# A change to a kernel

A Trainium2 kernel in raw Bass for eight cores. Each change is traced through the code before it is run; then its result is given, and at the end why.

## The inputs

From the reference program:

~~~python
kernel_name = 'mk_prb_d1_jaxref_1024_f81179'
def setup_inputs(seed: int = 0):
    np.random.seed(seed)
    _w = jnp.asarray
    def _L0_attn_setup():
        import jax, jax.numpy as jnp
        import numpy as np
        H = 16
        EPS = 1e-12
        def _l2norm(t):
            n = jnp.sqrt(jnp.sum(t * t, axis=-1, keepdims=True))
            return t / jnp.maximum(n, EPS)
        key = jax.random.key(seed)
        ks = jax.random.split(key, 7)
        B, L, D = (2, 2048, 1024)
        s = 0.02
        return {'x': jax.random.normal(ks[0], (B, L, D), dtype=jnp.float32), 'Wq': jax.random.normal(ks[1], (D, D), dtype=jnp.float32) * s, 'Wk': jax.random.normal(ks[2], (D, D), dtype=jnp.float32) * s, 'Wv': jax.random.normal(ks[3], (D, D), dtype=jnp.float32) * s, 'Wo': jax.random.normal(ks[4], (D, D), dtype=jnp.float32) * s, 'Wb': jax.random.normal(ks[5], (D, H), dtype=jnp.float32) * s, 'bb': jnp.zeros((H,), dtype=jnp.float32)}
    _L0_attn_in = _L0_attn_setup()
    def _L0_ffn_setup():
        import jax, jax.numpy as jnp
        import numpy as np
        MAX_VAL = 100.0
        key = jax.random.key(seed)
        k1, k2, k3 = jax.random.split(key, 3)
        B, S, D_IN, D_OUT = (4, 8192, 1024, 1024)
        x = jax.random.normal(k1, (B, S, D_IN), dtype=jnp.float32)
        weights = jax.random.normal(k2, (D_OUT, D_IN), dtype=jnp.float32)
        scale = jnp.ones((D_OUT,), dtype=jnp.float32)
        bias = jax.random.normal(k3, (D_OUT,), dtype=jnp.float32)
        return {'x': x, 'weights': weights, 'scale': scale, 'bias': bias}
    _L0_ffn_in = _L0_ffn_setup()
    _d = {
        "L0_attn_x": _L0_attn_in["x"],
        "L0_attn_Wq": _L0_attn_in["Wq"],
        "L0_attn_Wk": _L0_attn_in["Wk"],
        "L0_attn_Wv": _L0_attn_in["Wv"],
        "L0_attn_Wo": _L0_attn_in["Wo"],
        "L0_attn_Wb": _L0_attn_in["Wb"],
        "L0_attn_bb": _L0_attn_in["bb"],
        "L0_ffn_weights": _L0_ffn_in["weights"],
        "L0_ffn_scale": _L0_ffn_in["scale"],
        "L0_ffn_bias": _L0_ffn_in["bias"],
    }
    _x0 = _d["L0_attn_x"]
    _d["L0_attn_x"] = jax.random.normal(jax.random.fold_in(jax.random.key(seed), 1), (16, 2048, 1024), dtype=_x0.dtype)
    del _x0
    return _d
~~~

## The kernel

This version passes the check below. Parts that the changes do not touch are left out, as marked.

~~~python
import numpy as np
import concourse.bass as bass
import concourse.mybir as mybir
from concourse.bass_utils import run_bass_kernel_spmd
F32 = mybir.dt.float32
BF16 = mybir.dt.bfloat16
AF = mybir.ActivationFunctionType
ALU = mybir.AluOpType
AX = mybir.AxisListType
D = 1024
H = 16
DH = 64
NT = D // 128
PAIRS = H // 2
TL = 128
LN_EPS = 1e-5
L2_EPS = 1e-12
CLIP = 100.0
LEAD = 4
XS = 4
XNS = 2
XTS = 5
KS = 5
QS = 4
OS = 6
CS = 2
def mixed(t):
    if t <= LEAD:
        return []
    if t < LEAD + 4:
        u = t - LEAD - 1
        return [2 * u, 2 * u + 1]
    return [t - 2]
def bank_tables(ntl):
    number, bank_of, before, latest = {}, {}, {}, {}
    def add(key, bank, name, count):
        number[key] = len(number)
        bank_of[key] = bank
        before[key] = latest.get(bank)
        latest[bank] = (name, count)
    def first(kind, name, t):
        for j in range(2):
            add((kind, t, j), 2 * t + j, name, 2 * t + j + 1)
    rot = [0]
    def turn(key, name, count):
        add(key, rot[0] % 7, name, count)
        rot[0] += 1
    def pair(kind, name, t):
        for j in range(2):
            turn((kind, t, j), name, 2 * t + j + 1)
    add(("x", 0), 4, "x_turned", 1)
    add(("x", 1), 5, "x_turned", 2)
    add(("x", 2), 6, "x_turned", 3)
    add(("x", 3), 7, "x_turned", 4)
# ... lines 55 to 65 left out
    def score(t):
        for i in range(4):
            turn(("s", t, i), "masked", 4 * t + i + 1)
    def context(t):
        for half in range(2):
            turn(("c", t, half), "ctx_ev", 2 * t + half + 1)
    last = ntl - 1
    turn(("b", LEAD), "z_done", 2)
    pair("k", "kh_done", LEAD)
    pair("q", "qh_done", LEAD)
    turn(("v", LEAD, 0), "v_ev", 2 * LEAD + 1)
    turn(("b", LEAD + 1), "z_done", 3)
    turn(("v", LEAD, 1), "v_ev", 2 * LEAD + 2)
    score(0)
    pair("y", "y_ev", LEAD)
    for t in range(LEAD + 1, last):
        a = mixed(t)[-1]
        early = t < LEAD + 4
        s = a if early else t - 1
        score(s)
        context(s - 1)
        pair("k", "kh_done", t)
        pair("q", "qh_done", t)
        turn(("b", t + 1), "z_done", t + 1 - LEAD + 2)
        if early:
            pair("w", "w_add", s - 1)
        pair("v", "v_ev", t)
# ... lines 93 to 96 left out
        pair("w", "w_add", a)
    score(last - 1)
    context(last - 2)
    pair("k", "kh_done", last)
    pair("q", "qh_done", last)
    pair("v", "v_ev", last)
    pair("w", "w_add", last - 2)
# ... lines 104 to 112 left out
def build_program(NB=2, L=2048):
    CH = L // TL
    NTL = NB * CH
    LAST = NTL - 1
    nc = bass.Bass("TRN2", target_bir_lowering=False)
    x_hbm = nc.dram_tensor("x", [NB * L, D], F32, kind="ExternalInput").ap()
    wq_hbm = nc.dram_tensor("wq", [D, D], F32, kind="ExternalInput").ap()
    wk_hbm = nc.dram_tensor("wk", [D, D], F32, kind="ExternalInput").ap()
    wv_hbm = nc.dram_tensor("wv", [D, D], F32, kind="ExternalInput").ap()
    wo_hbm = nc.dram_tensor("wo", [D, D], F32, kind="ExternalInput").ap()
    wb_hbm = nc.dram_tensor("wb", [128, NT * H], F32, kind="ExternalInput").ap()
    bb_hbm = nc.dram_tensor("bb", [1, H], F32, kind="ExternalInput").ap()
    wfT_hbm = nc.dram_tensor("wfT", [D, D], F32, kind="ExternalInput").ap()
    fsc_hbm = nc.dram_tensor("fsc", [1, D], F32, kind="ExternalInput").ap()
    fbi_hbm = nc.dram_tensor("fbi", [1, D], F32, kind="ExternalInput").ap()
    out_hbm = nc.dram_tensor("out", [NB * L, D], F32, kind="ExternalOutput").ap()
    Wq = nc.alloc_sbuf_tensor("Wq", [128, NT * D], BF16)
    Wk = nc.alloc_sbuf_tensor("Wk", [128, NT * D], BF16)
    Wv = nc.alloc_sbuf_tensor("Wv", [128, NT * D], BF16)
    Wo = nc.alloc_sbuf_tensor("Wo", [128, NT * D], BF16)
    Wf = nc.alloc_sbuf_tensor("Wf", [128, NT * D], BF16)
    Wb = nc.alloc_sbuf_tensor("Wb", [128, NT * H], BF16)
    bb = nc.alloc_sbuf_tensor("bb_all", [128, H], F32)
    bias = nc.alloc_sbuf_tensor("bias_all", [128, D], F32)
    scale = nc.alloc_sbuf_tensor("scale_all", [128, D], BF16)
    ident = nc.alloc_sbuf_tensor("ident", [128, TL], BF16)
    mask = nc.alloc_sbuf_tensor("mask", [128, TL], BF16)
    iota = nc.alloc_sbuf_tensor("iota", [128, TL], F32)
    eps = nc.alloc_sbuf_tensor("eps", [128, 1], F32)
    xf = nc.alloc_sbuf_tensor("xf", [128, XS * D], F32)
    xn = nc.alloc_sbuf_tensor("xn", [128, XNS * D], BF16)
    xnT = nc.alloc_sbuf_tensor("xnT", [128, XTS * D], BF16)
    kh = nc.alloc_sbuf_tensor("kh", [128, KS * D], BF16)
    kT = nc.alloc_sbuf_tensor("kT", [128, KS * D], BF16)
    qh = nc.alloc_sbuf_tensor("qh", [128, QS * D], BF16)
    qT = nc.alloc_sbuf_tensor("qT", [128, KS * D], BF16)
    vt = nc.alloc_sbuf_tensor("vt", [128, KS * D], BF16)
    sT = nc.alloc_sbuf_tensor("sT", [128, 2 * D], BF16)
    ctxT = nc.alloc_sbuf_tensor("ctxT", [128, CS * D], BF16)
    Sb = nc.alloc_sbuf_tensor("Sb", [128, 2 * 512], BF16)
    outt = nc.alloc_sbuf_tensor("outt", [128, OS * D], F32)
    sq = nc.alloc_sbuf_tensor("sq", [128, 2 * 512], F32)
    bn = nc.alloc_sbuf_tensor("bn", [128, 12], F32)
    mv = nc.alloc_sbuf_tensor("mv", [128, 4 * 2], F32)
    lnv = nc.alloc_sbuf_tensor("lnv", [128, 4], F32)
    rstd = nc.alloc_sbuf_tensor("rstd", [128, 4], F32)
    nmr = nc.alloc_sbuf_tensor("nmr", [128, 4], F32)
    zb = nc.alloc_sbuf_tensor("zb", [128, LEAD * H], F32)
    ez = nc.alloc_sbuf_tensor("ez", [128, LEAD * H], F32)
    lz = nc.alloc_sbuf_tensor("lz", [128, LEAD * H], F32)
    beta = nc.alloc_sbuf_tensor("beta", [128, LEAD * H], F32)
    ssk = nc.alloc_sbuf_tensor("ssk", [128, 2 * H], F32)
    lnk = nc.alloc_sbuf_tensor("lnk", [128, 2 * H], F32)
    rk = nc.alloc_sbuf_tensor("rk", [128, 2 * H], F32)
    fk = nc.alloc_sbuf_tensor("fk", [128, 2 * H], F32)
    ssq = nc.alloc_sbuf_tensor("ssq", [128, 2 * H], F32)
    lnq = nc.alloc_sbuf_tensor("lnq", [128, 2 * H], F32)
    rq = nc.alloc_sbuf_tensor("rq", [128, 2 * H], F32)
    pS = nc.alloc_psum_tensor("pS", [128, 512], F32)
    pB = [nc.alloc_psum_tensor(f"pB{i}", [128, 512], F32) for i in range(7)]
    banks = [p[:, :] for p in pB] + [pS[:, :]]
    fill, bank_of, before = bank_tables(NTL)
    def new_sem(name):
        return nc.alloc_semaphore(name=name)
# ... lines 177 to 180 left out
    wk_landed = [new_sem(f"wk_landed{i}") for i in range(NT)]
    wq_landed = [new_sem(f"wq_landed{i}") for i in range(NT)]
    wv_landed = [new_sem(f"wv_landed{i}") for i in range(NT)]
    wo_landed = [new_sem(f"wo_landed{i}") for i in range(NT)]
    wf_landed = [new_sem(f"wf_landed{i}") for i in range(NT)]
    wb_landed = new_sem("wb_landed")
    bb_landed = new_sem("bb_landed")
    bias_landed = new_sem("bias_landed")
    scale_landed = new_sem("scale_landed")
    x_added = [new_sem(f"x_added{i}") for i in range(OS)]
    stored = [new_sem(f"stored{i}") for i in range(OS)]
    bank_full = new_sem("bank_full")
# ... lines 193 to 201 left out
    guard_k = new_sem("guard_k")
# ... lines 203 to 213 left out
    sq_done = new_sem("sq_done")
# ... lines 215 to 217 left out
    frees = {n: new_sem(n) for n in ("x_turned", "z_done", "kh_done", "qh_done", "v_ev", "y_ev", "w_add",
                                      "masked", "ctx_ev")}
    def slot(buf, t, n, c0=0, c1=D):
        return buf[:, (t % n) * D + c0:(t % n) * D + c1]
    def turns(t, n, first=0):
        return 16 * len(range(first + (t - first) % n, t + 1, n))
    def bank(key):
        return banks[bank_of[key]]
    def beta_count(t):
        return 1 if t < LEAD else t - LEAD + 2
    def last_in_batch(t):
        return t % CH == CH - 1
    def pe_program(pe):
        def claim(key):
            if before[key] is not None:
                name, count = before[key]
                pe.wait_ge(frees[name], count)
            return bank(key)
        def xnT_ready(t):
            if t < LEAD:
                pe.wait_ge(frees["x_turned"], t + 1)
            else:
                pe.wait_ge(xnT_landed[t % XTS], turns(t, XTS, LEAD))
        def turn_x(t):
            pe.wait_ge(affine, t + 1)
            dst = bank(("x", t)).bitcast(BF16)
            for i in range(NT):
                ins = pe.transpose(dst[:, i * 128:i * 128 + 128], slot(xn, t, XNS, i * 128, i * 128 + 128),
                                   ident[:, :])
            ins.then_inc(bank_full, 1)
        def slices(kind, W, tiles, there=None):
            for di in range(NT):
                if there is not None:
                    there(di)
                for t in tiles:
                    for j in range(2):
                        key = (kind, t, j)
                        if di == 0:
                            claim(key)
                            if j == 0:
                                xnT_ready(t)
                        ins = pe.matmul(bank(key), slot(xnT, t, XTS, di * 128, di * 128 + 128),
                                        W[:, di * D + j * 512:di * D + j * 512 + 512],
                                        start=(di == 0), stop=(di == NT - 1))
                        if di == NT - 1:
                            ins.then_inc(bank_full, 1)
        def value_slice(di):
            if di >= 4 and di - 2 < LEAD:
                turn_x(di - 2)
            pe.wait_ge(wv_landed[di], 16)
        def ffn_slice(di):
            pe.wait_ge(sign_done, di + 1)
        def key_slice(di):
            pe.wait_ge(wk_landed[di], 16)
        def query_slice(di):
            pe.wait_ge(wq_landed[di], 16)
        def first_betas():
            b = claim(("b", 0))
            pe.wait_ge(wb_landed, 16)
            for t in range(LEAD):
                for di in range(NT):
                    ins = pe.matmul(b[:, t * H:(t + 1) * H], slot(xnT, t, XTS, di * 128, di * 128 + 128),
                                    Wb[:, di * H:(di + 1) * H], start=(di == 0), stop=(di == NT - 1))
            ins.then_inc(bank_full, 1)
        def beta_logits(t):
            b = claim(("b", t))
            xnT_ready(t)
            for di in range(NT):
                ins = pe.matmul(b[:, 0:H], slot(xnT, t, XTS, di * 128, di * 128 + 128),
                                Wb[:, di * H:(di + 1) * H], start=(di == 0), stop=(di == NT - 1))
            ins.then_inc(bank_full, 1)
        def project(kind, W, t, j, ahead=None, at=2):
            b = claim((kind, t, j))
            for di in range(NT):
                if di == at and ahead is not None:
                    group_ready(*ahead)
                if di == 6 and ahead is not None:
                    queries_turned(ahead[0])
                ins = pe.matmul(b, slot(xnT, t, XTS, di * 128, di * 128 + 128),
                                W[:, di * D + j * 512:di * D + j * 512 + 512],
                                start=(di == 0), stop=(di == NT - 1))
            ins.then_inc(bank_full, 1)
        def mix_half(t, j, ahead=None):
            b = claim(("w", t, j))
            for c in range(PAIRS):
                p = 2 * (c % 4) + c // 4
                if c == 2 and ahead is not None:
                    group_ready(*ahead)
                if c == 6 and ahead is not None:
                    queries_turned(ahead[0])
                if j == 0 and c % 4 == 0:
                    pe.wait_ge(frees["ctx_ev"], 2 * t + c // 4 + 1)
                if t == 0 and j == 0:
                    pe.wait_ge(wo_landed[p], 16)
                ins = pe.matmul(b, slot(ctxT, t, CS, c * 128, c * 128 + 128),
                                Wo[:, p * D + j * 512:p * D + j * 512 + 512],
                                start=(c == 0), stop=(c == PAIRS - 1))
            ins.then_inc(bank_full, 1)
        def mix(t, ahead=None):
            mix_half(t, 0)
            mix_half(t, 1, ahead)
# ... lines 319 to 332 left out
        def queries_turned(s):
            if s is not None:
                pe.wait_ge(qT_landed[s % KS], turns(s, KS))
        def scores(t):
            for half in range(2):
                into = [bank(("s", t, 2 * half)), bank(("s", t, 2 * half + 1))]
                for i in range(4):
                    c0 = (t % KS) * D + (4 * half + i) * 128
                    for h01 in range(2):
                        rows = slice(64 * h01, 64 * h01 + 64)
                        for k01 in range(2):
                            ins = pe.matmul(into[h01][64 * k01:64 * k01 + 64, i * 128:(i + 1) * 128],
                                            kT[rows, c0 + 64 * k01:c0 + 64 * k01 + 64], qT[rows, c0:c0 + 128],
                                            start=True, stop=True)
                        if i == 3:
                            ins.then_inc(bank_full, 1)
        def context(t):
            first = t % CH == 0
            into = [bank(("c", t, 0)), claim(("c", t, 1))]
            if not first:
                for i in range(4):
                    for half in range(2):
                        p = 2 * i + half
                        for h01 in range(2):
                            head = slice(64 * h01, 64 * h01 + 64)
                            rows = slice(64 * (h01 ^ half), 64 * (h01 ^ half) + 64)
                            s0 = ((t - 1) % 2) * 512 + p * 64
                            c0 = (t % KS) * D + p * 128
                            pe.matmul(into[half][rows, i * 128:(i + 1) * 128], Sb[head, s0:s0 + 64],
                                      qT[head, c0:c0 + 128], start=(i == 0), stop=True, skip_group_check=True)
            for half in range(2):
                for i in range(4):
                    p = 2 * i + half
                    for h01 in range(2):
                        rows = slice(64 * (h01 ^ half), 64 * (h01 ^ half) + 64)
                        v0 = (t % KS) * D + p * 128 + 64 * h01
                        s0 = (p // 4) * D + h01 * 512 + (p % 4) * 128
                        ins = pe.matmul(into[half][rows, i * 128:(i + 1) * 128], vt[:, v0:v0 + 64],
                                        sT[:, s0:s0 + 128], start=(first and i == 0), stop=True, skip_group_check=True)
                ins.then_inc(bank_full, 1)
            if last_in_batch(t):
                return
            for p in range(PAIRS):
                for h01 in range(2):
                    rows = slice(64 * h01, 64 * h01 + 64)
                    c0 = (t % KS) * D + p * 128 + 64 * h01
                    ins = pe.matmul(pS[rows, 64 * p:64 * p + 64], kh[:, c0:c0 + 64], vt[:, c0:c0 + 64],
                                    start=False, stop=True, skip_group_check=True)
            ins.then_inc(state_full, 1)
        pe.wait_ge(ident_done, 1)
        turn_x(0)
        turn_x(1)
# ... lines 385 to 391 left out
        for t in range(2, LEAD):
            project("y", Wf, t, 0)
            project("y", Wf, t, 1)
        slices("k", Wk, (0,), key_slice)
        for t in range(1, LEAD):
            project("k", Wk, t, 0)
            project("k", Wk, t, 1)
        slices("q", Wq, (0,), query_slice)
        for t in range(1, LEAD):
            project("q", Wq, t, 0)
            project("q", Wq, t, 1)
        t = LEAD
        beta_logits(t)
        project("k", Wk, t, 0)
        project("k", Wk, t, 1)
        project("q", Wq, t, 0)
        project("q", Wq, t, 1)
        project("v", Wv, t, 0)
        beta_logits(t + 1)
        project("v", Wv, t, 1, (0, None), at=6)
        scores(0)
        project("y", Wf, t, 0)
        project("y", Wf, t, 1, (1, 0))
        for t in range(LEAD + 1, LEAD + 4):
            u, a = mixed(t)
            scores(a)
            context(u)
            project("k", Wk, t, 0)
            project("k", Wk, t, 1)
            project("q", Wq, t, 0)
            project("q", Wq, t, 1)
            beta_logits(t + 1)
            mix(u)
            project("v", Wv, t, 0)
            project("v", Wv, t, 1, (a + 1, a))
# ... lines 427 to 431 left out
        for t in range(LEAD + 4, LAST):
            scores(t - 1)
            context(t - 2)
            project("k", Wk, t, 0)
            project("k", Wk, t, 1)
            project("q", Wq, t, 0)
            project("q", Wq, t, 1)
            beta_logits(t + 1)
            project("v", Wv, t, 0)
            project("v", Wv, t, 1)
            project("y", Wf, t, 0)
            project("y", Wf, t, 1)
            mix(t - 2, (t, t - 1))
        scores(LAST - 1)
        context(LAST - 2)
        project("k", Wk, LAST, 0)
        project("k", Wk, LAST, 1)
        project("q", Wq, LAST, 0)
        project("q", Wq, LAST, 1)
        project("v", Wv, LAST, 0)
# ... lines 452 to 461 left out
    def act_program(act):
        steps = [0]
        def settle(ins):
            steps[0] += 1
            ins.then_inc(act_step, 1)
            act.wait_ge(act_step, steps[0])
        def rstd_of(t):
            c = t % 4
            act.wait_ge(stats_done, t + 1)
            settle(act.activation(lnv[:, c:c + 1], mv[:, 2 * c + 1:2 * c + 2], AF.Ln, bias=eps[:, :]))
            act.activation(rstd[:, c:c + 1], lnv[:, c:c + 1], AF.Exp, scale=-0.5).then_inc(rstd_done, 1)
        def normalise(t):
            c = t % 4
            act.wait_ge(nmr_done, t - LEAD + 1)
            u = t - XNS
            if u < LEAD:
                act.wait_ge(bank_full, fill[("x", u)] + 1)
            else:
                act.wait_ge(xnT_landed[u % XTS], turns(u, XTS, LEAD))
            act.activation(slot(xn, t, XNS), slot(xf, t, XS), AF.Identity,
                           bias=nmr[:, c:c + 1], scale=rstd[:, c:c + 1]).then_inc(affine, 1)
        def xnT_evac(t):
            act.wait_ge(bank_full, fill[("x", t)] + 1)
            act.copy(slot(xnT, t, XTS), bank(("x", t)).bitcast(BF16)).then_inc(frees["x_turned"], 1)
        def beta_of(t, c0, c1):
            act.wait_ge(frees["z_done"], beta_count(t))
            settle(act.activation(ez[:, c0:c1], zb[:, c0:c1], AF.Exp, scale=-1.0))
            settle(act.activation(lz[:, c0:c1], ez[:, c0:c1], AF.Ln, bias=1.0))
            act.activation(beta[:, c0:c1], lz[:, c0:c1], AF.Exp, scale=-1.0).then_inc(beta_done, 1)
        def square(key, n):
            act.wait_ge(bank_full, fill[key] + 1)
            if n >= 2:
                act.wait_ge(sum_done, n - 1)
            act.activation(sq[:, (n % 2) * 512:(n % 2 + 1) * 512], bank(key), AF.Square).then_inc(sq_done, 1)
        def rk_of(t):
            c = slice((t % 2) * H, (t % 2 + 1) * H)
            act.wait_ge(guard_k, t + 1)
            settle(act.activation(lnk[:, c], ssk[:, c], AF.Ln))
            act.activation(rk[:, c], lnk[:, c], AF.Exp, scale=-0.5).then_inc(rk_done, 1)
        def rq_of(t):
            c = slice((t % 2) * H, (t % 2 + 1) * H)
            act.wait_ge(guard_q, t + 1)
            settle(act.activation(lnq[:, c], ssq[:, c], AF.Ln))
            act.activation(rq[:, c], lnq[:, c], AF.Exp, scale=-0.5).then_inc(rq_done, 1)
        def v_evac(t, j):
            key = ("v", t, j)
            act.wait_ge(bank_full, fill[key] + 1)
            act.copy(slot(vt, t, KS, j * 512, j * 512 + 512), bank(key)).then_inc(frees["v_ev"], 1)
        def ctx_evac(t, half):
            key = ("c", t, half)
            act.wait_ge(bank_full, fill[key] + 1)
            act.copy(slot(ctxT, t, CS, half * 512, half * 512 + 512), bank(key)).then_inc(frees["ctx_ev"], 1)
        def spad_evac(t):
            if last_in_batch(t):
                return
            act.wait_ge(state_full, t - t // CH + 1)
            act.copy(Sb[:, (t % 2) * 512:(t % 2 + 1) * 512], pS[:, :]).then_inc(spad_ev, 1)
# ... lines 519 to 545 left out
            n += 2
            rq_of(t)
        t = LEAD
        square(("k", t, 0), n)
        square(("k", t, 1), n + 1)
        beta_of(t, (t % LEAD) * H, (t % LEAD + 1) * H)
        rk_of(t)
        square(("q", t, 0), n + 2)
        square(("q", t, 1), n + 3)
        n += 4
        rq_of(t)
        v_evac(t, 0)
        v_evac(t, 1)
        beta_of(t + 1, ((t + 1) % LEAD) * H, ((t + 1) % LEAD + 1) * H)
        rstd_of(t + 2)
        normalise(t + 2)
        for t in range(LEAD + 1, NTL):
            u = mixed(t)[0]
            ctx_evac(u, 0)
            ctx_evac(u, 1)
            spad_evac(u)
            square(("k", t, 0), n)
            square(("k", t, 1), n + 1)
            rk_of(t)
            square(("q", t, 0), n + 2)
            square(("q", t, 1), n + 3)
            n += 4
            rq_of(t)
            v_evac(t, 0)
            v_evac(t, 1)
            if t + 1 < NTL:
                beta_of(t + 1, ((t + 1) % LEAD) * H, ((t + 1) % LEAD + 1) * H)
            if t + 2 < NTL:
                rstd_of(t + 2)
                normalise(t + 2)
# ... lines 581 to 588 left out
    def dve_program(v):
        def stats(t):
            c = t % 4
            v.wait_ge(x_landed[t % XS], turns(t, XS))
            if t > 0:
                v.wait_ge(stats_done, t)
            v.bn_stats(bn[:, 0:6], slot(xf, t, XS, 0, 512))
            v.bn_stats(bn[:, 6:12], slot(xf, t, XS, 512, 1024)).then_inc(bn_done, 1)
            v.wait_ge(bn_done, t + 1)
            v.bn_aggr(mv[:, 2 * c:2 * c + 2], bn[:, :]).then_inc(stats_done, 1)
        def shift(t):
            c = t % 4
            v.wait_ge(rstd_done, t + 1)
            v.wait_ge(stats_done, t + 1)
            v.tensor_scalar(nmr[:, c:c + 1], mv[:, 2 * c:2 * c + 1], -1.0, rstd[:, c:c + 1],
                            ALU.mult, ALU.mult).then_inc(nmr_done, 1)
        def first_affine(t):
            v.wait_ge(rstd_done, t + 1)
            v.wait_ge(stats_done, t + 1)
            if t >= XNS:
                v.wait_ge(bank_full, fill[("x", t - XNS)] + 1)
            v.tensor_scalar(slot(xn, t, XNS), slot(xf, t, XS), mv[:, 2 * t:2 * t + 1], rstd[:, t:t + 1],
                            ALU.subtract, ALU.mult).then_inc(affine, 1)
        def first_logits():
            v.wait_ge(bb_landed, 16)
            v.wait_ge(bank_full, fill[("b", 0)] + 1)
            v.tensor_tensor(zb[:, :].rearrange("p (a c) -> p a c", c=H),
                            bank(("b", 0))[:, 0:LEAD * H].rearrange("p (a c) -> p a c", c=H),
                            bb[:, :].unsqueeze(1).broadcast_to([128, LEAD, H]), ALU.add).then_inc(frees["z_done"], 1)
        def logits(t):
            key = ("b", t)
            c = slice((t % LEAD) * H, (t % LEAD + 1) * H)
            v.wait_ge(bank_full, fill[key] + 1)
            v.wait_ge(beta_done, beta_count(t) - 1)
            v.tensor_tensor(zb[:, c], bank(key)[:, 0:H], bb[:, :], ALU.add).then_inc(frees["z_done"], 1)
        def head_sums(ss, t, n, j):
            c0 = (t % 2) * H + j * 8
            v.wait_ge(sq_done, n + 1)
            v.tensor_reduce(ss[:, c0:c0 + 8],
                            sq[:, (n % 2) * 512:(n % 2 + 1) * 512].rearrange("p (a c) -> p a c", c=DH),
                            AX.X, ALU.add).then_inc(sum_done, 1)
        def guard(ss, t, n, sem):
            c = slice((t % 2) * H, (t % 2 + 1) * H)
            v.wait_ge(sum_done, n)
            v.tensor_scalar(ss[:, c], ss[:, c], L2_EPS * L2_EPS, None, ALU.max).then_inc(sem, 1)
        def scaled(dst, key, by, name):
            c0 = (key[1] % 2) * H + key[2] * 8
            src = bank(key).rearrange("p (a c) -> p a c", c=DH)
            v.tensor_tensor(dst.rearrange("p (a c) -> p a c", c=DH), src,
                            by[:, c0:c0 + 8].unsqueeze(2).broadcast_to([128, 8, DH]),
                            ALU.mult).then_inc(frees[name], 1)
        def key_factor(t):
            c = slice((t % 2) * H, (t % 2 + 1) * H)
            v.wait_ge(rk_done, t + 1)
            v.wait_ge(beta_done, beta_count(t))
            v.tensor_tensor(fk[:, c], rk[:, c], beta[:, (t % LEAD) * H:(t % LEAD + 1) * H],
                            ALU.mult).then_inc(fk_done, 1)
        def keys_half(t, j):
            if t >= KS:
                v.wait_ge(kT_landed[t % KS], turns(t - KS, KS))
                v.wait_ge(state_full, t - KS - (t - KS) // CH + (0 if last_in_batch(t - KS) else 1))
            v.wait_ge(fk_done, t + 1)
            scaled(slot(kh, t, KS, j * 512, j * 512 + 512), ("k", t, j), fk, "kh_done")
        def queries_half(t, j):
            v.wait_ge(rq_done, t + 1)
            if t >= QS:
                u = t - QS
                v.wait_ge(qT_landed[u % KS], turns(u, KS))
            scaled(slot(qh, t, QS, j * 512, j * 512 + 512), ("q", t, j), rq, "qh_done")
        def keys(t):
            keys_half(t, 0)
            keys_half(t, 1)
        def queries(t):
            queries_half(t, 0)
            queries_half(t, 1)
        def mask_scores(t):
            for i in range(4):
                key = ("s", t, i)
                v.wait_ge(bank_full, fill[key] + 1)
                if i == 0 and t > 0:
                    v.wait_ge(bank_full, fill[("c", t - 1, 1)] + 1)
                v.tensor_tensor(sT[:, i * 512:(i + 1) * 512].rearrange("p (a c) -> p a c", c=TL),
                                bank(key).rearrange("p (a c) -> p a c", c=TL),
                                mask[:, :].unsqueeze(1).broadcast_to([128, 4, TL]),
                                ALU.mult).then_inc(frees["masked"], 1)
        def ffn(t, j):
            key = ("y", t, j)
            o = slot(outt, t, OS, j * 512, j * 512 + 512)
            if j == 0 and t >= OS:
                v.wait_ge(stored[t % OS], turns(t - OS, OS))
            v.wait_ge(bank_full, fill[key] + 1)
            v.tensor_tensor(o, bank(key), bias[:, j * 512:j * 512 + 512], ALU.add).then_inc(frees["y_ev"], 1)
        def clip(t):
            v.wait_ge(frees["y_ev"], 2 * t + 2)
            v.tensor_scalar(slot(outt, t, OS), slot(outt, t, OS), CLIP, -CLIP, ALU.min, ALU.max).then_inc(clipped, 1)
        def mix(t):
            for j in range(2):
                key = ("w", t, j)
                o = slot(outt, t, OS, j * 512, j * 512 + 512)
                v.wait_ge(bank_full, fill[key] + 1)
                if j == 0:
                    v.wait_ge(clipped, t + 1)
                    if t >= LAST - 1:
                        v.wait_ge(x_in, t - LAST + 2)
                v.tensor_tensor(o, o, bank(key), ALU.add).then_inc(frees["w_add"], 1)
        def add_x(t):
            v.wait_ge(clipped, t + 1)
            v.tensor_tensor(slot(outt, t, OS), slot(outt, t, OS), slot(xf, t, XS), ALU.add).then_inc(x_in, 1)
        def sign(i):
            w = Wf[:, i * D:(i + 1) * D]
            v.wait_ge(wf_landed[i], 16)
            v.tensor_scalar(w, slot(outt, i, OS), 0.0, 0.5, ALU.is_ge, ALU.subtract).then_inc(compared, 1)
            v.wait_ge(compared, i + 1)
            v.tensor_tensor(w, w, scale[:, :], ALU.mult).then_inc(sign_done, 1)
# ... lines 703 to 753 left out
            queries_half(t, 0)
        queries_half(LEAD - 1, 1)
        t = LEAD
        logits(t)
        head_sums(ssk, t, n, 0)
        head_sums(ssk, t, n + 1, 1)
        guard(ssk, t, n + 2, guard_k)
        v.wait_ge(frees["qh_done"], 2 * LEAD)
        v.memset(pS[:, :], 0.0).then_inc(state_zero, 1)
        key_factor(t)
        keys(t)
        head_sums(ssq, t, n + 2, 0)
        head_sums(ssq, t, n + 3, 1)
        n += 4
        guard(ssq, t, n, guard_q)
        queries(t)
        mask_scores(0)
        logits(t + 1)
        stats(t + 2)
        shift(t + 2)
        ffn(t, 0)
        ffn(t, 1)
        clip(t)
        for t in range(LEAD + 1, NTL):
            u = mixed(t)[0]
            mask_scores(u + 1)
            if last_in_batch(u):
                v.wait_ge(bank_full, fill[("c", u, 1)] + 1)
                v.memset(pS[:, :], 0.0).then_inc(state_zero, 1)
            head_sums(ssk, t, n, 0)
            head_sums(ssk, t, n + 1, 1)
            guard(ssk, t, n + 2, guard_k)
            head_sums(ssq, t, n + 2, 0)
            key_factor(t)
            keys_half(t, 0)
            head_sums(ssq, t, n + 3, 1)
            n += 4
            guard(ssq, t, n, guard_q)
            keys_half(t, 1)
            queries(t)
            if t == LAST:
                break
            logits(t + 1)
            if t < LEAD + 4:
                mix(u)
            if t + 2 < NTL:
# ... lines 800 to 821 left out
    def pool_program(pool):
        pool.iota(iota[:, :], [[1, TL]], base=0, channel_multiplier=-1,
                  allow_small_or_imprecise_dtypes=True).then_inc(iota_done, 1)
        for i in range(NT):
            pool.dma_start(Wv[:, i * D:(i + 1) * D], wv_hbm[i * 128:(i + 1) * 128, :]).then_inc(wv_landed[i], 16)
        pool.dma_start(scale[:, :], fsc_hbm.broadcast_to([128, D])).then_inc(scale_landed, 16)
        for i in range(NT):
            if i >= OS:
                pool.wait_ge(compared, i - OS + 1)
            pool.dma_start(slot(outt, i, OS), wfT_hbm[i * 128:(i + 1) * 128, :]).then_inc(wf_landed[i], 16)
            if i == 0:
                pool.dma_start(Wb[:, :], wb_hbm).then_inc(wb_landed, 16)
        for W, hbm, landed in ((Wk, wk_hbm, wk_landed), (Wq, wq_hbm, wq_landed)):
            for i in range(NT):
                pool.dma_start(W[:, i * D:(i + 1) * D], hbm[i * 128:(i + 1) * 128, :]).then_inc(landed[i], 16)
        pool.wait_ge(qT_landed[0], 16)
        for i in range(NT):
            pool.dma_start(Wo[:, i * D:(i + 1) * D], wo_hbm[i * 128:(i + 1) * 128, :]).then_inc(wo_landed[i], 16)
        for t in range(LAST - 1):
            pool.wait_ge(frees["w_add"], 2 * t + 2)
            pool.dma_start(slot(outt, t, OS), x_hbm[t * TL:(t + 1) * TL, :],
                           accum_op=ALU.add).then_inc(x_added[t % OS], 16)
    def sp_program(sp):
        def load(t):
            if t >= XS:
                sp.wait_ge(affine, t - XS + 1)
            sp.dma_start(slot(xf, t, XS), x_hbm[t * TL:(t + 1) * TL, :]).then_inc(x_landed[t % XS], 16)
        def turn_x(t):
            sp.wait_ge(affine, t + 1)
            if t >= XTS:
                u = t - XTS
                last = ("q", u, 1) if u < LEAD else ("y", u, 1)
                sp.wait_ge(bank_full, fill[last] + 1)
            sp.dma_start_transpose(slot(xnT, t, XTS).rearrange("p (a c) -> p a c", c=TL),
                                   slot(xn, t, XNS)).then_inc(xnT_landed[t % XTS], 16)
        def turn_k(t):
            sp.wait_ge(frees["kh_done"], 2 * t + 2)
            if t >= KS:
                sp.wait_ge(bank_full, fill[("s", t - KS, 3)] + 1)
            sp.dma_start_transpose(slot(kT, t, KS).rearrange("p (a c) -> p a c", c=TL),
                                   slot(kh, t, KS)).then_inc(kT_landed[t % KS], 16)
        def turn_q(t):
            sp.wait_ge(frees["qh_done"], 2 * t + 2)
            if t >= KS:
                sp.wait_ge(bank_full, fill[("c", t - KS, 1)] + 1)
            sp.dma_start_transpose(slot(qT, t, KS).rearrange("p (a c) -> p a c", c=TL),
                                   slot(qh, t, QS)).then_inc(qT_landed[t % KS], 16)
        def store(t):
            sp.wait_ge(x_added[t % OS], turns(t, OS))
            sp.dma_start(out_hbm[t * TL:(t + 1) * TL, :], slot(outt, t, OS)).then_inc(stored[t % OS], 16)
        for t in range(LEAD):
            load(t)
        sp.dma_start(bb[:, :], bb_hbm.broadcast_to([128, H])).then_inc(bb_landed, 16)
        sp.wait_ge(wv_landed[NT - 1], 16)
        load(LEAD)
        sp.dma_start(bias[:, :], fbi_hbm.broadcast_to([128, D])).then_inc(bias_landed, 16)
        load(LEAD + 1)
        turn_x(LEAD)
# ... lines 880 to 915 left out
def swap_heads(w):
    return np.ascontiguousarray(w.reshape(PAIRS // 2, 2, 2, DH, D)[:, [[0, 0], [1, 1]], [[0, 1], [1, 0]]].reshape(D, D))
def beta_blocks(w):
    return np.ascontiguousarray(w.reshape(NT, 128, H).transpose(1, 0, 2).reshape(128, NT * H))
def host_layout(m):
    m = dict(m)
    m["wb"] = beta_blocks(m["wb"])
    m["wo"] = swap_heads(m["wo"])
    m["x"] = np.ascontiguousarray(m["x"].reshape(-1, D))
    m["wfT"] = np.ascontiguousarray(m.pop("wf").T)
    return m
def kernel(L0_attn_x, L0_attn_Wq, L0_attn_Wk, L0_attn_Wv, L0_attn_Wo,
           L0_attn_Wb, L0_attn_bb, L0_ffn_weights, L0_ffn_scale, L0_ffn_bias):
    B, L, D_ = L0_attn_x.shape
# ... lines 930 to 939 left out
        bb=np.ascontiguousarray(np.asarray(L0_attn_bb, dtype=np.float32).reshape(1, H)),
# ... lines 941 to 952 left out
~~~

## The check

Each version is built for the chip and then run in the instruction-level simulator with its race detector on. The run must end, and the outputs must be finite and agree with the reference within bounds. A version can fail by a data race, a semaphore race, a deadlock, NaN or inf, wrong values, a read of memory that it has not written, or a refusal by the build. The simulator fills memory that was never written with NaN and refuses most reads of bytes that still belong to an earlier tile.

## Change 1, to the kernel above

~~~diff
--- before.py
+++ after.py
@@ -24,6 +24,14 @@
 QS = 4
 OS = 6
 CS = 2
+KW = D + H
+KEY_HEADS = ((0, 5), (5, 10), (10, 16))
+def heads(kind, t, j):
+    if kind == "k" and t >= LEAD:
+        return KEY_HEADS[j]
+    return 8 * j, 8 * j + 8
+def keys_count(t):
+    return 2 * (min(t, LEAD - 1) + 1) + 3 * max(0, t - LEAD + 1)
 def mixed(t):
     if t <= LEAD:
         return []
@@ -48,6 +56,9 @@
     def pair(kind, name, t):
         for j in range(2):
             turn((kind, t, j), name, 2 * t + j + 1)
+    def key_banks(t):
+        for j in range(3):
+            turn(("k", t, j), "kh_done", keys_count(t) - 2 + j)
     add(("x", 0), 4, "x_turned", 1)
     add(("x", 1), 5, "x_turned", 2)
     add(("x", 2), 6, "x_turned", 3)
@@ -70,12 +81,9 @@
         for half in range(2):
             turn(("c", t, half), "ctx_ev", 2 * t + half + 1)
     last = ntl - 1
-    turn(("b", LEAD), "z_done", 2)
-    pair("k", "kh_done", LEAD)
+    key_banks(LEAD)
     pair("q", "qh_done", LEAD)
-    turn(("v", LEAD, 0), "v_ev", 2 * LEAD + 1)
-    turn(("b", LEAD + 1), "z_done", 3)
-    turn(("v", LEAD, 1), "v_ev", 2 * LEAD + 2)
+    pair("v", "v_ev", LEAD)
     score(0)
     pair("y", "y_ev", LEAD)
     for t in range(LEAD + 1, last):
@@ -84,9 +92,8 @@
         s = a if early else t - 1
         score(s)
         context(s - 1)
-        pair("k", "kh_done", t)
+        key_banks(t)
         pair("q", "qh_done", t)
-        turn(("b", t + 1), "z_done", t + 1 - LEAD + 2)
         if early:
             pair("w", "w_add", s - 1)
         pair("v", "v_ev", t)
@@ -97,7 +104,7 @@
         pair("w", "w_add", a)
     score(last - 1)
     context(last - 2)
-    pair("k", "kh_done", last)
+    key_banks(last)
     pair("q", "qh_done", last)
     pair("v", "v_ev", last)
     pair("w", "w_add", last - 2)
@@ -127,7 +134,7 @@
     fbi_hbm = nc.dram_tensor("fbi", [1, D], F32, kind="ExternalInput").ap()
     out_hbm = nc.dram_tensor("out", [NB * L, D], F32, kind="ExternalOutput").ap()
     Wq = nc.alloc_sbuf_tensor("Wq", [128, NT * D], BF16)
-    Wk = nc.alloc_sbuf_tensor("Wk", [128, NT * D], BF16)
+    Wk = nc.alloc_sbuf_tensor("Wk", [128, NT * KW], BF16)
     Wv = nc.alloc_sbuf_tensor("Wv", [128, NT * D], BF16)
     Wo = nc.alloc_sbuf_tensor("Wo", [128, NT * D], BF16)
     Wf = nc.alloc_sbuf_tensor("Wf", [128, NT * D], BF16)
@@ -184,6 +191,7 @@
     wo_landed = [new_sem(f"wo_landed{i}") for i in range(NT)]
     wf_landed = [new_sem(f"wf_landed{i}") for i in range(NT)]
     wb_landed = new_sem("wb_landed")
+    wb_placed = new_sem("wb_placed")
     bb_landed = new_sem("bb_landed")
     bias_landed = new_sem("bias_landed")
     scale_landed = new_sem("scale_landed")
@@ -245,7 +253,7 @@
                 ins = pe.transpose(dst[:, i * 128:i * 128 + 128], slot(xn, t, XNS, i * 128, i * 128 + 128),
                                    ident[:, :])
             ins.then_inc(bank_full, 1)
-        def slices(kind, W, tiles, there=None):
+        def slices(kind, W, tiles, there=None, stride=D):
             for di in range(NT):
                 if there is not None:
                     there(di)
@@ -257,7 +265,7 @@
                             if j == 0:
                                 xnT_ready(t)
                         ins = pe.matmul(bank(key), slot(xnT, t, XTS, di * 128, di * 128 + 128),
-                                        W[:, di * D + j * 512:di * D + j * 512 + 512],
+                                        W[:, di * stride + j * 512:di * stride + j * 512 + 512],
                                         start=(di == 0), stop=(di == NT - 1))
                         if di == NT - 1:
                             ins.then_inc(bank_full, 1)
@@ -279,14 +287,21 @@
                     ins = pe.matmul(b[:, t * H:(t + 1) * H], slot(xnT, t, XTS, di * 128, di * 128 + 128),
                                     Wb[:, di * H:(di + 1) * H], start=(di == 0), stop=(di == NT - 1))
             ins.then_inc(bank_full, 1)
-        def beta_logits(t):
-            b = claim(("b", t))
-            xnT_ready(t)
-            for di in range(NT):
-                ins = pe.matmul(b[:, 0:H], slot(xnT, t, XTS, di * 128, di * 128 + 128),
-                                Wb[:, di * H:(di + 1) * H], start=(di == 0), stop=(di == NT - 1))
-            ins.then_inc(bank_full, 1)
+        def keys_with_beta(t):
+            if t == LEAD:
+                pe.wait_ge(wb_placed, 1)
+            for j in range(3):
+                b = claim(("k", t, j))
+                if j == 0:
+                    xnT_ready(t)
+                c0 = KEY_HEADS[j][0] * DH
+                c1 = KEY_HEADS[j][1] * DH if j < 2 else KW
+                for di in range(NT):
+                    ins = pe.matmul(b[:, 0:c1 - c0], slot(xnT, t, XTS, di * 128, di * 128 + 128),
+                                    Wk[:, di * KW + c0:di * KW + c1], start=(di == 0), stop=(di == NT - 1))
+                ins.then_inc(bank_full, 1)
         def project(kind, W, t, j, ahead=None, at=2):
+            stride = KW if kind == "k" else D
             b = claim((kind, t, j))
             for di in range(NT):
                 if di == at and ahead is not None:
@@ -294,7 +309,7 @@
                 if di == 6 and ahead is not None:
                     queries_turned(ahead[0])
                 ins = pe.matmul(b, slot(xnT, t, XTS, di * 128, di * 128 + 128),
-                                W[:, di * D + j * 512:di * D + j * 512 + 512],
+                                W[:, di * stride + j * 512:di * stride + j * 512 + 512],
                                 start=(di == 0), stop=(di == NT - 1))
             ins.then_inc(bank_full, 1)
         def mix_half(t, j, ahead=None):
@@ -392,7 +407,7 @@
         for t in range(2, LEAD):
             project("y", Wf, t, 0)
             project("y", Wf, t, 1)
-        slices("k", Wk, (0,), key_slice)
+        slices("k", Wk, (0,), key_slice, KW)
         for t in range(1, LEAD):
             project("k", Wk, t, 0)
             project("k", Wk, t, 1)
@@ -401,13 +416,10 @@
             project("q", Wq, t, 0)
             project("q", Wq, t, 1)
         t = LEAD
-        beta_logits(t)
-        project("k", Wk, t, 0)
-        project("k", Wk, t, 1)
+        keys_with_beta(t)
         project("q", Wq, t, 0)
         project("q", Wq, t, 1)
         project("v", Wv, t, 0)
-        beta_logits(t + 1)
         project("v", Wv, t, 1, (0, None), at=6)
         scores(0)
         project("y", Wf, t, 0)
@@ -416,11 +428,9 @@
             u, a = mixed(t)
             scores(a)
             context(u)
-            project("k", Wk, t, 0)
-            project("k", Wk, t, 1)
+            keys_with_beta(t)
             project("q", Wq, t, 0)
             project("q", Wq, t, 1)
-            beta_logits(t + 1)
             mix(u)
             project("v", Wv, t, 0)
             project("v", Wv, t, 1, (a + 1, a))
@@ -432,11 +442,9 @@
         for t in range(LEAD + 4, LAST):
             scores(t - 1)
             context(t - 2)
-            project("k", Wk, t, 0)
-            project("k", Wk, t, 1)
+            keys_with_beta(t)
             project("q", Wq, t, 0)
             project("q", Wq, t, 1)
-            beta_logits(t + 1)
             project("v", Wv, t, 0)
             project("v", Wv, t, 1)
             project("y", Wf, t, 0)
@@ -444,8 +452,7 @@
             mix(t - 2, (t, t - 1))
         scores(LAST - 1)
         context(LAST - 2)
-        project("k", Wk, LAST, 0)
-        project("k", Wk, LAST, 1)
+        keys_with_beta(LAST)
         project("q", Wq, LAST, 0)
         project("q", Wq, LAST, 1)
         project("v", Wv, LAST, 0)
@@ -492,7 +499,9 @@
             act.wait_ge(bank_full, fill[key] + 1)
             if n >= 2:
                 act.wait_ge(sum_done, n - 1)
-            act.activation(sq[:, (n % 2) * 512:(n % 2 + 1) * 512], bank(key), AF.Square).then_inc(sq_done, 1)
+            h0, h1 = heads(*key)
+            w = (h1 - h0) * DH
+            act.activation(sq[:, (n % 2) * 512:(n % 2) * 512 + w], bank(key)[:, 0:w], AF.Square).then_inc(sq_done, 1)
         def rk_of(t):
             c = slice((t % 2) * H, (t % 2 + 1) * H)
             act.wait_ge(guard_k, t + 1)
@@ -546,17 +555,16 @@
             n += 2
             rq_of(t)
         t = LEAD
-        square(("k", t, 0), n)
-        square(("k", t, 1), n + 1)
+        for j in range(3):
+            square(("k", t, j), n + j)
         beta_of(t, (t % LEAD) * H, (t % LEAD + 1) * H)
         rk_of(t)
-        square(("q", t, 0), n + 2)
-        square(("q", t, 1), n + 3)
-        n += 4
+        square(("q", t, 0), n + 3)
+        square(("q", t, 1), n + 4)
+        n += 5
         rq_of(t)
         v_evac(t, 0)
         v_evac(t, 1)
-        beta_of(t + 1, ((t + 1) % LEAD) * H, ((t + 1) % LEAD + 1) * H)
         rstd_of(t + 2)
         normalise(t + 2)
         for t in range(LEAD + 1, NTL):
@@ -564,17 +572,16 @@
             ctx_evac(u, 0)
             ctx_evac(u, 1)
             spad_evac(u)
-            square(("k", t, 0), n)
-            square(("k", t, 1), n + 1)
+            for j in range(3):
+                square(("k", t, j), n + j)
+            beta_of(t, (t % LEAD) * H, (t % LEAD + 1) * H)
             rk_of(t)
-            square(("q", t, 0), n + 2)
-            square(("q", t, 1), n + 3)
-            n += 4
+            square(("q", t, 0), n + 3)
+            square(("q", t, 1), n + 4)
+            n += 5
             rq_of(t)
             v_evac(t, 0)
             v_evac(t, 1)
-            if t + 1 < NTL:
-                beta_of(t + 1, ((t + 1) % LEAD) * H, ((t + 1) % LEAD + 1) * H)
             if t + 2 < NTL:
                 rstd_of(t + 2)
                 normalise(t + 2)
@@ -616,26 +623,29 @@
                             bank(("b", 0))[:, 0:LEAD * H].rearrange("p (a c) -> p a c", c=H),
                             bb[:, :].unsqueeze(1).broadcast_to([128, LEAD, H]), ALU.add).then_inc(frees["z_done"], 1)
         def logits(t):
-            key = ("b", t)
+            key = ("k", t, 2)
             c = slice((t % LEAD) * H, (t % LEAD + 1) * H)
+            w = (KEY_HEADS[2][1] - KEY_HEADS[2][0]) * DH
             v.wait_ge(bank_full, fill[key] + 1)
             v.wait_ge(beta_done, beta_count(t) - 1)
-            v.tensor_tensor(zb[:, c], bank(key)[:, 0:H], bb[:, :], ALU.add).then_inc(frees["z_done"], 1)
+            v.tensor_tensor(zb[:, c], bank(key)[:, w:w + H], bb[:, :], ALU.add).then_inc(frees["z_done"], 1)
         def head_sums(ss, t, n, j):
-            c0 = (t % 2) * H + j * 8
+            h0, h1 = heads("k" if ss is ssk else "q", t, j)
+            c0 = (t % 2) * H + h0
             v.wait_ge(sq_done, n + 1)
-            v.tensor_reduce(ss[:, c0:c0 + 8],
-                            sq[:, (n % 2) * 512:(n % 2 + 1) * 512].rearrange("p (a c) -> p a c", c=DH),
+            v.tensor_reduce(ss[:, c0:c0 + h1 - h0],
+                            sq[:, (n % 2) * 512:(n % 2) * 512 + (h1 - h0) * DH].rearrange("p (a c) -> p a c", c=DH),
                             AX.X, ALU.add).then_inc(sum_done, 1)
         def guard(ss, t, n, sem):
             c = slice((t % 2) * H, (t % 2 + 1) * H)
             v.wait_ge(sum_done, n)
             v.tensor_scalar(ss[:, c], ss[:, c], L2_EPS * L2_EPS, None, ALU.max).then_inc(sem, 1)
         def scaled(dst, key, by, name):
-            c0 = (key[1] % 2) * H + key[2] * 8
-            src = bank(key).rearrange("p (a c) -> p a c", c=DH)
+            h0, h1 = heads(*key)
+            c0 = (key[1] % 2) * H + h0
+            src = bank(key)[:, 0:(h1 - h0) * DH].rearrange("p (a c) -> p a c", c=DH)
             v.tensor_tensor(dst.rearrange("p (a c) -> p a c", c=DH), src,
-                            by[:, c0:c0 + 8].unsqueeze(2).broadcast_to([128, 8, DH]),
+                            by[:, c0:c0 + h1 - h0].unsqueeze(2).broadcast_to([128, h1 - h0, DH]),
                             ALU.mult).then_inc(frees[name], 1)
         def key_factor(t):
             c = slice((t % 2) * H, (t % 2 + 1) * H)
@@ -648,16 +658,14 @@
                 v.wait_ge(kT_landed[t % KS], turns(t - KS, KS))
                 v.wait_ge(state_full, t - KS - (t - KS) // CH + (0 if last_in_batch(t - KS) else 1))
             v.wait_ge(fk_done, t + 1)
-            scaled(slot(kh, t, KS, j * 512, j * 512 + 512), ("k", t, j), fk, "kh_done")
+            h0, h1 = heads("k", t, j)
+            scaled(slot(kh, t, KS, h0 * DH, h1 * DH), ("k", t, j), fk, "kh_done")
         def queries_half(t, j):
             v.wait_ge(rq_done, t + 1)
             if t >= QS:
                 u = t - QS
                 v.wait_ge(qT_landed[u % KS], turns(u, KS))
             scaled(slot(qh, t, QS, j * 512, j * 512 + 512), ("q", t, j), rq, "qh_done")
-        def keys(t):
-            keys_half(t, 0)
-            keys_half(t, 1)
         def queries(t):
             queries_half(t, 0)
             queries_half(t, 1)
@@ -754,21 +762,22 @@
             queries_half(t, 0)
         queries_half(LEAD - 1, 1)
         t = LEAD
-        logits(t)
         head_sums(ssk, t, n, 0)
         head_sums(ssk, t, n + 1, 1)
-        guard(ssk, t, n + 2, guard_k)
+        logits(t)
+        head_sums(ssk, t, n + 2, 2)
+        guard(ssk, t, n + 3, guard_k)
         v.wait_ge(frees["qh_done"], 2 * LEAD)
         v.memset(pS[:, :], 0.0).then_inc(state_zero, 1)
         key_factor(t)
-        keys(t)
-        head_sums(ssq, t, n + 2, 0)
-        head_sums(ssq, t, n + 3, 1)
-        n += 4
+        for j in range(3):
+            keys_half(t, j)
+        head_sums(ssq, t, n + 3, 0)
+        head_sums(ssq, t, n + 4, 1)
+        n += 5
         guard(ssq, t, n, guard_q)
         queries(t)
         mask_scores(0)
-        logits(t + 1)
         stats(t + 2)
         shift(t + 2)
         ffn(t, 0)
@@ -782,18 +791,20 @@
                 v.memset(pS[:, :], 0.0).then_inc(state_zero, 1)
             head_sums(ssk, t, n, 0)
             head_sums(ssk, t, n + 1, 1)
-            guard(ssk, t, n + 2, guard_k)
-            head_sums(ssq, t, n + 2, 0)
+            logits(t)
+            head_sums(ssk, t, n + 2, 2)
+            guard(ssk, t, n + 3, guard_k)
+            head_sums(ssq, t, n + 3, 0)
             key_factor(t)
             keys_half(t, 0)
-            head_sums(ssq, t, n + 3, 1)
-            n += 4
+            keys_half(t, 1)
+            head_sums(ssq, t, n + 4, 1)
+            n += 5
             guard(ssq, t, n, guard_q)
-            keys_half(t, 1)
+            keys_half(t, 2)
             queries(t)
             if t == LAST:
                 break
-            logits(t + 1)
             if t < LEAD + 4:
                 mix(u)
             if t + 2 < NTL:
@@ -831,9 +842,13 @@
             pool.dma_start(slot(outt, i, OS), wfT_hbm[i * 128:(i + 1) * 128, :]).then_inc(wf_landed[i], 16)
             if i == 0:
                 pool.dma_start(Wb[:, :], wb_hbm).then_inc(wb_landed, 16)
-        for W, hbm, landed in ((Wk, wk_hbm, wk_landed), (Wq, wq_hbm, wq_landed)):
+        for W, hbm, landed, stride in ((Wk, wk_hbm, wk_landed, KW), (Wq, wq_hbm, wq_landed, D)):
             for i in range(NT):
-                pool.dma_start(W[:, i * D:(i + 1) * D], hbm[i * 128:(i + 1) * 128, :]).then_inc(landed[i], 16)
+                pool.dma_start(W[:, i * stride:i * stride + D],
+                               hbm[i * 128:(i + 1) * 128, :]).then_inc(landed[i], 16)
+        pool.wait_ge(wb_landed, 16)
+        pool.tensor_copy(Wk[:, :].rearrange("p (a c) -> p a c", c=KW)[:, :, D:KW],
+                         Wb[:, :].rearrange("p (a c) -> p a c", c=H)).then_inc(wb_placed, 1)
         pool.wait_ge(qT_landed[0], 16)
         for i in range(NT):
             pool.dma_start(Wo[:, i * D:(i + 1) * D], wo_hbm[i * 128:(i + 1) * 128, :]).then_inc(wo_landed[i], 16)
@@ -855,7 +870,7 @@
             sp.dma_start_transpose(slot(xnT, t, XTS).rearrange("p (a c) -> p a c", c=TL),
                                    slot(xn, t, XNS)).then_inc(xnT_landed[t % XTS], 16)
         def turn_k(t):
-            sp.wait_ge(frees["kh_done"], 2 * t + 2)
+            sp.wait_ge(frees["kh_done"], keys_count(t))
             if t >= KS:
                 sp.wait_ge(bank_full, fill[("s", t - KS, 3)] + 1)
             sp.dma_start_transpose(slot(kT, t, KS).rearrange("p (a c) -> p a c", c=TL),
~~~

### Trace

1. The diff, in order.
   - Constants: `KW` = 1040 and `KEY_HEADS`. `heads` and `keys_count` are new.
   - `bank_tables`: `key_banks` adds three `("k",t,j)` turns for t >= 4. The `("b",t)` turns for t >= 4 go, and `v` at LEAD becomes a pair.
   - Buffers and semaphores: `Wk` becomes [128, 8*1040] BF16. `wb_placed` is new.
   - PE: `slices` and `project` take a stride. `keys_with_beta` replaces `beta_logits` and the two key projections.
   - ACT: `square` takes a width, tiles from LEAD on have three key squares, n advances by 5, and `beta_of(t)` moves into tile t.
   - DVE: `logits` reads columns 384:400 of `("k",t,2)`. `head_sums`, `scaled` and `keys_half` take head ranges, `keys` goes, and the orders change.
   - Pool: strided `Wk` loads, then a `tensor_copy` of `Wb` into `Wk`.
   - SP: `turn_k` waits for `keys_count(t)`.

2. Constants and counts. `keys_count(3)` = 8, `keys_count(4)` = 2*4+3 = 11, `keys_count(5)` = 14. `key_banks(4)` records 9, 10, 11. DVE increments `kh_done` eight times for tiles 0..3, then three times per tile, so the counts match. `turn_k(4)` waits for 11, which is all three parts.

3. SBUF space, in bytes per partition.
   - Four weights 65536, Wk 16640, Wb 256, bb 64, bias 4096, scale 2048, ident, mask and iota 1024, eps 4: 89668.
   - xf 16384, xn 4096, xnT, kh and kT 30720, qh 8192, qT and vt 20480: 169540.
   - sT 4096, ctxT 4096, Sb 2048, outt 24576, sq 4096: 208452.
   - The small tensors add 2048, giving 210500. The Trainium skill (SBUF) gives about 208 KiB usable, 212992. About 2.4 KB remains, enough for padding of the few tiny tensors.

4. Shapes. Key parts are 320, 320 and 384+16 = 400 fp32 columns, each inside one 512-column bank. For di=7, j=2 the weight columns are 7*1040+640 = 7920 to 8320, exactly the end of `Wk`. `kh` parts at 0:320, 320:640 and 640:1024 cover the slot.

5. Who writes the beta columns of `Wk`? Pool does `pool.wait_ge(wb_landed, 16)`, then copies [128,8,16] BF16 to columns 1024:1040 of each block. It touches SBUF only, which suits GpSimd. The key DMAs write columns 0:1024 of each block, so the bytes are disjoint from the copy. PE waits for `wb_placed` at t=4 before its first read of those columns. Columns 0:1024 were awaited in `key_slice`. No unwritten byte is read.

6. Does the bank order match the PE order? At LEAD the table has k0 k1 k2 q0 q1 v0 v1 s y y, and PE issues the same. Early tiles go s c k3 q2 w2 v2, as PE does. Steady tiles keep 17 turns: s4 c2 k3 q2 v2 y2 w2. `fill` therefore keeps PE's completion numbering in the printed parts. Lines of `bank_tables` and `group_ready` are left out.

7. Can the rotation by seven deadlock? In a steady tile k1 and k2 need s0 and s1 masked, q0 and q1 need s2 and s3, v0 and v1 need c0 and c1 evacuated, y0 and y1 need k0 and k1 scaled, and w0 and w1 need k2 and q0. Next, s0..s3 need q1, v0, v1, y0. DVE masks before the key work, ACT evacuates contexts first, and key scaling needs k and q products. Scaling k2 follows `guard_q`, which needs both q banks; PE issues those before w0. At LEAD, s0..s3 need k0, k1, k2, q0, none of which needs v1. No cycle appears.

8. The `sq` ring, now five uses per tile. Tile 4 has n=16: keys 16, 17, 18 and queries 19, 20; tile 5 starts at 21. `square(n)` waits for `sum_done` n-1, so `head_sums(n-2)` has finished. `square` 18 waits for 17, met by `head_sums` 16. DVE reads 16, 17, logits, 18, then guards at 19. `square` 19 follows `rk_of`, which needs that guard, and DVE reaches `head_sums` 19 directly after it. Both sides use the same parity, so the ring holds.

9. Betas. `logits(4)` waits for `beta_done` 1 and makes `z_done` 2; `beta_of(4)` waits for 2 and makes `beta_done` 2; `key_factor(4)` waits for 2. For t=5 the values are 2, 3, 3. `beta` slot t%4 is rewritten only after `logits(t)`, which follows `key_factor(t-4)` through `fk_done`. Removing `logits(t+1)` removes its matching ACT wait as well. Scaling k2 comes after `beta_done`, hence after `logits`, so the `kh_done` release covers both readers.

10. Who reads bank `("k",t,2)` together? ACT runs `square(("k", t, 2), n + 2)` after `bank_full >= fill[key] + 1` and `sum_done >= n+1`. DVE runs `logits(t)` after the same `bank_full` value and `beta_done`, with `head_sums(n+1)` ahead of it. Does anything order these two?
    - `logits` comes before `head_sums(ssk, t, n + 2, 2)`, the only DVE line that waits for that square. The wait of `head_sums(n+1)` is `sq_done >= n+2`, the square before.
    - `square(n+2)` needs only `sum_done` from `head_sums(n)`. Its order against `beta_of` is downstream, since `beta_of` follows the square. No wait runs the other way.

11. Timing of that pair at t=4. PE finishes k1, then streams eight matmuls of 400 columns, at least about 1.3 us. In that time the k1 square and its reduce can finish, so both engines may start on the one increment that fills k2. The accesses are ACT columns 0:384 and DVE columns 384:400 of the same bank, on all 128 partitions. Disjoint columns do not help: the Trainium skill (PSUM) states that a ScalarE read with a VectorE read of one bank and quadrant collides, with disjoint columns included, and must be guarded by bank. Before the change `logits` had its own bank, and `scaled` read a key bank only after the square, through `sq_done`, `guard_k` and `rk_done`.

12. Other sharing of banks. `scaled` on k0..k2 follows all three squares through `rk_done`. PE refills a key bank only after `kh_done`. `pS` is unchanged. Left-out lines that might call `keys` or use `("b", t)` cannot be checked here.

13. Weighing. Counts, bytes, initialisation and progress all close. The one open place is the unordered pair of reads of `("k",t,2)` by ACT and DVE, present on every tile from 4 on. No byte is both read and written there, so failure depends on the detector treating two readers of one bank as the conflict the chip has. If it does, tile 4 meets it first; otherwise the values come out right. The forecast is a PSUM bank conflict, with considerable doubt.

Verdict before the run: it fails with a data race (chance of passing: 47 in 100).

### Result

The version failed with a data race.

~~~text
PsumBankConflict: PSUM bank conflict (core 0): Activation READ(pB2) and the earlier DVE READ(pB2) both use PSUM bank 3, partitions 0-31, and nothing orders them: the earlier instruction is DVE instruction #104 and engine Activation is only synchronized with DVE instructions through #102.
Prior Instruction I-6456 : DVE TensorTensor out=[dt.float32@zb_set:[[64, 128], [1, 16]]] in=[dt.float32@pB2_set+384:[[512, 128], [1, 16]], dt.float32@bb_all_set:[[16, 128], [1, 16]]] op=AluOpType.add  update:S[z_done]++1
Current Instruction I-8543 : ACT Activation out=[dt.float32@sq_set:[[1024, 128], [1, 384]]] in=[dt.float32@pB2_set:[[512, 128], [1, 384]], 0, 1, 0] func=ActivationFunctionType.Square  update:S[sq_done]++1
~~~

## Trying a fix

Steps 10 and 11 found it: I-6456 is `logits(4)` reading pB2 from column 384, and I-8543 is `square(("k", 4, 2), 18)` reading columns 0:384. `logits` must follow that square; `head_sums(ssk, t, n + 2, 2)` already waits for it, so swapping both pairs suffices.

~~~diff
--- before.py
+++ after.py
@@ -765,6 +765,6 @@
         head_sums(ssk, t, n, 0)
         head_sums(ssk, t, n + 1, 1)
+        head_sums(ssk, t, n + 2, 2)
         logits(t)
-        head_sums(ssk, t, n + 2, 2)
         guard(ssk, t, n + 3, guard_k)
         v.wait_ge(frees["qh_done"], 2 * LEAD)
@@ -792,6 +792,6 @@
             head_sums(ssk, t, n, 0)
             head_sums(ssk, t, n + 1, 1)
+            head_sums(ssk, t, n + 2, 2)
             logits(t)
-            head_sums(ssk, t, n + 2, 2)
             guard(ssk, t, n + 3, guard_k)
             head_sums(ssq, t, n + 3, 0)
~~~

The reduce waits for `sq_done` n+3, so DVE reaches `logits` only after ACT has finished the third key square. That square needs only `sum_done` n+1, and `beta_of` follows it on ACT, so no wait cycle appears. No count or byte of space changes. ACT reads no key bank after its square. The remaining risk is a fault further on, in left-out lines or in the new bank rotation, that the early stop at tile 4 hid. Chance of passing: 88 in 100.

The patched version passed the check.

The run confirms that swapping both pairs ends the report; the patched version was not run on a chip. It cures the fault and gives up the overlap of the bias add with the third square; the add now also follows the reduce. "needs only `sum_done` n+1" is false: that square also waits for `bank_full`. "`logits` must follow that square" is too strict: the bank rule asks only that a wait orders the two reads, in either direction. Placing the message at tile 4 leaned on left-out `bank_tables` lines. The hunks were tested only together.

## Why change 1 failed

The deciding rule, in the message and the Trainium skill (PSUM), is that two engines may not use one bank and quadrant at once, reads at disjoint columns included. The skill measured wrong data and an error for ScalarE and VectorE reads that overlap, so the outputs could be wrong on a chip (not run).

Before the change the logits had their own bank `("b", t)`, and `scaled` followed the squares through `rk_done`.

The trace in hindsight. The forecast was right, and by the reported pair: steps 10 and 11 hold.

One phrase in step 10 is false: "the only DVE line that waits for that square". It is the first one; `head_sums(ssq, t, n + 3, 0)` waits for `sq_done` n+4, which covers it as well, and in the failing version both come after `logits`.

Step 8 is false for the tile it numbers where it says that DVE reaches `head_sums` 19 directly after the guard. At tile 4 the `pS` memset, `key_factor(t)` and three `keys_half` calls come between them; only from tile 5 on does the query sum follow the guard directly. The `sq` ring holds all the same, since of the sums square 20 waits only for those through `head_sums` 18.

The result settles step 13's doubt: the detector does report two readers of one bank. Steps 6 and 12 rested partly on left-out lines; the patched version's pass shows no fault there.

To carry over. When a change lets two engines use the same quadrant of one PSUM bank, two reads included, check that a wait orders the two accesses; disjoint columns and a shared "bank full" wait do not make them safe.
